# A change to a kernel

A Trainium2 kernel in raw Bass. Each change is traced through the code before it is run; then its result is given, and at the end why.

## The inputs

From the reference program:

~~~python
kernel_name = 'mk_conv_preact_d2_conv_nchw256_4bc721'
~~~

The reference program's inputs, by name, type and shape:

~~~text
x: float32 [8, 256, 64, 64]
L0_conv_w_qkv: float32 [768, 256, 1, 1]
L0_conv_w_dw: float32 [768, 1, 5, 5]
L0_conv_w_pw: float32 [768, 8, 1, 1]
L0_conv_w_proj: float32 [256, 512, 1, 1]
L1_conv_weight: float32 [256, 256, 3, 3]
L1_conv_bias: float32 [256]
~~~

## The kernel

This version passes the check below. Parts that the changes do not touch are left out, as marked.

~~~python
import concourse.bass as bass
from concourse import mybir
from contextlib import ExitStack
C, S = 256, 64
NPIX = S * S
HEADS = 32
D = 8
BLK = 4
POS = BLK * BLK
NBLK = NPIX // POS
GW = S // BLK + 1
GRID = GW * GW
CHUNK = 512
NCH = NPIX // CHUNK
ER = 11
# ... lines 16 to 23 stand in the diff
SA = S0 * SC
SQ = float(NPIX)
# ... lines 26 to 28 left out
f32, f16 = mybir.dt.float32, mybir.dt.float16
# ... lines 30 to 32 left out
def view(t, off, *dims):
    base = t[:]
    return bass.AP(base.tensor, base.offset + off, [list(base.ap[0])] + [list(d) for d in dims])
def dview(t, off, *dims):
    return bass.AP(t.tensor, off, [list(d) for d in dims])
def grid_offset(n):
    py, px = (2 * n) // BLK, (2 * n) % BLK
    ay, ax = (py + 2) % BLK, (px + 2) % BLK
    iy, ix = (py + 2) // BLK, (px + 2) // BLK
    return (ay * BLK + ax) * GRID + iy * GW + ix
class Signal:
    def __init__(self, sem, per, unit=1):
        self.sem, self.per, self.unit = sem, per, unit
    def credit(self, engine):
        engine.sem_inc(self.sem, self.per * self.unit)
    def at(self, b, i):
        return b * (self.per * self.unit) + (self.per + i + 1) * self.unit
# ... lines 50 to 61 left out
    return dict(stat=sb("stat", [128, 2, NCH, 6], f32), aggr=sb("aggr", [128, 2, 2], f32),
                small=sb("small", [128, 10, 2], f32), rs=sb("rs", [128, 2], f32),
                nb=sb("nb", [128, 2], f32), root=sb("root", [128, 2], f32))
# ... lines 65 to 69 left out
def phase_direct(nc, K):
    NB, bank = K.NB, K.bank
    with ExitStack() as st:
        def sb(name, shape, dt):
            return st.enter_context(nc.sbuf_tensor("d_" + name, shape, dt))
        signals = []
        def signal(name, per, unit=1):
            signals.append(Signal(st.enter_context(nc.semaphore("d_" + name)), per, unit))
            return signals[-1]
        wqh = sb("wqh", [128, 2, 768], f16)
        wql = sb("wql", [128, 2, 768], f16)
# ... lines 81 to 87 stand in the diff
        zero = sb("zero", [128, 1], f32)
        A = normalised_attention_tiles(sb, 1)
# ... lines 90 to 95 left out
        after = (ebuf_at[1] + BLK * 2 * EROW) // 2
# ... lines 97 to 105 left out
        zeroed = signal("zeroed", 6)
        const_in, const_done = signal("const_in", 4, 16), signal("const_done", 2)
        taps_in, pad_zeroed, pad_chain = signal("taps_in", 2, 16), signal("pad_zeroed", 2), signal("pad_chain", 1)
        padded, pad_stored = signal("padded", 1), [signal(f"pad_stored{i}", BLK, 16) for i in range(2)]
        x_in = [signal(f"x_in{i}", 1, 16) for i in range(NCH // 2)]
        stats_done = signal("stats_done", 1)
        mean_full, v2_ready, var_full = signal("mean_full", 1), signal("v2_ready", 1), signal("var_full", 1)
        var_ready, root_done, gn_done = signal("var_ready", 1), signal("root_done", 1), signal("gn_done", 1)
# ... lines 114 to 122 stand in the diff
        chain = signal("chain", LINKS)
        bd_ready, bd_full, bdt_done = signal("bd_ready", 2), signal("bd_full", 2), signal("bdt_done", 2)
# ... lines 125 to 131 left out
        def bank_of(kind, i, n=0):
            return {"p": (i * NCH + n) % 3, "o": 3 + 4 * n, "tk": 4 + n % 2, "tv": (6, 2)[n % 2], "den": 4, "rb": 5 + n,
                    "kv": 7, "bd": 7, "we": 7}[kind]
        def ps(key):
# ... lines 136 to 143 stand in the diff
            body(e, 0, False, NB > 1)
            if NB > 2:
# ... lines 146 to 151 left out
        with nc.Block() as block:
            @block.sync
            def _(sp):
                def load_x(b, n):
                    sp.wait_ge(xl_done[0].sem, xl_done[0].at(b - 1, 2 * n + 1))
                    sp.wait_ge(xl_done[1].sem, xl_done[1].at(b - 1, 2 * n + 1))
                    sp.dma_start(X[:, :, 2 * n * CHUNK:2 * (n + 1) * CHUNK],
# ... lines 159 to 171 stand in the diff
                                                    (NPIX, 128), (128 * NPIX, 2), (1, CHUNK)))\
                        .then_inc(xr_in[n % 2].sem, 16)
                def store_o(b, n):
                    sp.wait_ge(o_done.sem, o_done.at(b, 2 * n + 1))
                    sp.dma_start(dview(K.x1a, b * (C * NPIX) + n * CHUNK,
                                       (NPIX, 128), (128 * NPIX, 2), (1, CHUNK)), XR[n % 2][:])\
                        .then_inc(xr_out[n % 2].sem, 16)
                def first(sp):
                    for dst, src in ((K.id32[:], K.ident), (K.mask8[:], K.mask), (K.headsel[:], K.hsel), (K.bias[:], K.b1)):
                        sp.dma_start(dst, src).then_inc(const_in.sem, 16)
# ... lines 182 to 203 left out
                def body(sp, b, attends, more):
# ... lines 205 to 212 left out
                            store_grid(b, i // NCH)
                    for T in range(3, 6):
# ... lines 215 to 221 stand in the diff
                    sp.wait_ge(s.sem, s.at(NB - 1, NCH // 2 - 1))
            @block.gpsimd
            def _(pool):
                def first(pool):
# ... lines 226 to 228 left out
                    for g in G:
                        pool.memset(g[:], 0.0).then_inc(zeroed.sem, 1)
                    for t in TV:
                        pool.memset(t[:], 1.0).then_inc(zeroed.sem, 1)
                    pool.memset(zero[:], 0.0).then_inc(zeroed.sem, 1)
                    pool.wait_ge(zeroed.sem, zeroed.at(0, 5))
                    for n in range(NCH):
                        split_x(0, n, low=False)
                    for at in ebuf_at:
                        pool.memset(view(RF16, at, (1, BLK * 2 * EROW)), 0.0).then_inc(pad_zeroed.sem, 1)
                def attend(b, i):
                    n = i // 2 - 1
                    if i % 2 and 0 <= n < NCH:
                        for t in range(2):
                            pool.wait_ge(qh_done.sem, qh_done.at(b, 2 * n + t))
                            pool.tensor_tensor(A["qhl"][n % 2][:, t, 1, :], A["qf"][n % 2][:, t, :],
                                               A["qhl"][n % 2][:, t, 0, :], ALU.subtract).then_inc(ql_done.sem, 1)
                def split_x(b, n, low=True):
                    pool.wait_ge(xf_done.sem, xf_done.at(b, 2 * n + 1))
                    pool.wait_ge(p_full.sem, p_full.at(b - 1, 5 * NCH + n))
# ... lines 249 to 263 left out
            def _(act):
# ... lines 265 to 267 left out
                def normalise(b, i):
                    n, ct = i // 2, i % 2
                    act.wait_ge(gn_done.sem, gn_done.at(b, 0))
                    act.activation(X[:, ct, cols(n)], X[:, ct, cols(n)], ACT.Identity,
                                   bias=N["nb"][:, ct:ct + 1], scale=N["rs"][:, ct:ct + 1]).then_inc(xf_done.sem, 1)
                def x_high(b, n):
# ... lines 274 to 293 stand in the diff
                        .then_inc(tk_high.sem, 1)
                    act.wait_ge(tv_full.sem, tv_full.at(b, i))
                    act.activation(view(TV[g % 2], 0, (130, n), (1, 128)),
                                   view(ps(("tv", t, g)), 0, (128, n), (1, 128)), ACT.Copy).then_inc(tv_high.sem, 1)
                def copy_bdt(b, t):
                    act.wait_ge(bd_full.sem, bd_full.at(b, t))
                    act.activation(A["BDT"][:], ps(("bd", t))[:, 0:128], ACT.Copy).then_inc(bdt_done.sem, 1)
                def projection_high(b, t):
                    act.wait_ge(we_full.sem, we_full.at(b, t))
                    act.activation(WE[:, t, 0, :], ps(("we", t))[:, 0:256], ACT.Copy).then_inc(we_high.sem, 1)
                def repeat_reciprocals(b, n):
                    act.wait_ge(rd_done.sem, rd_done.at(b, n))
                    act.wait_ge(rb_full.sem, rb_full.at(b, 2 * (n - 2) + 1))
                    act.activation(view(A["rdx"][n % 2], 0, (D, 128), (1, D)), view(A["rden"][n % 2], 0, (1, 128), (0, D)),
                                   ACT.Copy).then_inc(rx_done.sem, 1)
# ... lines 309 to 320 left out
                def attend(b, i):
# ... lines 322 to 324 left out
                    elif i % 2 and 1 <= s <= NCH:
# ... lines 326 to 332 stand in the diff
                        split_transposed(b, 0, g)
                        if more and g == 1:
                            root(b + 1)
# ... lines 336 to 349 stand in the diff
                            copy_bdt(b, 0)
                    projection_high(b, 0)
# ... lines 352 to 358 stand in the diff
                            copy_bdt(b, 1)
# ... lines 360 to 362 left out
            def _(dve):
# ... lines 364 to 390 left out
                def scale_and_offset(b):
# ... lines 392 to 395 left out
                    link(nc.vector.tensor_scalar(small[:, 8, :], small[:, 7, :], -0.5 * SX, 1.5 * SX, ALU.mult, ALU.add))
# ... lines 397 to 399 left out
                def x_low(b, n, ct):
# ... lines 401 to 414 stand in the diff
                        .then_inc(tk_low.sem, 1)
                    dve.wait_ge(tv_high.sem, tv_high.at(b, i))
                    nc.vector.tensor_tensor(view(TV[g % 2], 4 * 130, (130, n), (1, 128)),
                                            view(ps(("tv", t, g)), 0, (128, n), (1, 128)),
                                            view(TV[g % 2], 0, (130, n), (1, 128)), ALU.subtract)\
                        .then_inc(tv_low.sem, 1)
                def averages(b, t):
                    dve.wait_ge(kv_done.sem, kv_done.at(b, t * NG + NG - 1))
# ... lines 423 to 435 left out
                def reciprocals(b, n):
                    dve.wait_ge(den_full.sem, den_full.at(b, n))
                    dve.wait_ge(rd_done.sem, rd_done.at(b, n - 2))
                    nc.vector.tensor_scalar(A["dsum"][n % 2][:], ps(("den", n))[:, 0:128], EPS_ATT * S0 * S0 / NPIX, None,
                                            ALU.add).then_inc(den_read.sem, 1)
# ... lines 441 to 450 left out
                def add_x(b, n):
                    dve.wait_ge(xr_in[n % 2].sem, xr_in[n % 2].at(b, n // 2))
                    for mt in range(2):
                        dve.wait_ge(o_full.sem, o_full.at(b, 2 * n + mt))
                        nc.vector.scalar_tensor_tensor(XR[n % 2][:, mt, :], ps(("o", n, mt))[:], 1.0 / (SQ * S0),
                                                       XR[n % 2][:, mt, :], ALU.mult, ALU.add).then_inc(o_done.sem, 1)
# ... lines 457 to 461 left out
                def pad_kernels(t):
# ... lines 463 to 474 left out
                    if t >= 2:
                        dve.wait_ge(pad_stored[t % 2].sem, pad_stored[t % 2].at(0, BLK * (t // 2) - 1))
# ... lines 477 to 484 left out
                def first(dve):
                    dve.wait_ge(const_in.sem, const_in.at(0, 3))
                    nc.vector.tensor_copy(K.id16[:], K.id32[:]).then_inc(const_done.sem, 1)
                    nc.vector.tensor_scalar(K.gavg[:], K.mask8[:], 1.0 / D, None, ALU.mult).then_inc(const_done.sem, 1)
# ... lines 489 to 491 left out
                    for kt in range(2):
                        nc.vector.scalar_tensor_tensor(wql[:, kt, :], view(RF, kt * 768, (1, 768)), SW, wqh[:, kt, :],
                                                       ALU.mult, ALU.subtract).then_inc(w_low.sem, 1)
# ... lines 495 to 515 left out
                def body(dve, b, attends, more):
# ... lines 517 to 523 stand in the diff
                            stats(b + 1, i - 4)
                        if not attends and i % 3 == 2 and 5 <= i < 23:
                            pad_kernels(i // 3 - 1)
                        if more and i == 20:
                            aggregate()
                        if more and i == 23:
                            group_deviation(b + 1)
                    for g in range(NG):
                        split_transposed(b, 0, g)
                        if more and g == 1:
                            group_variance(b + 1)
                        if more and g == 2:
# ... lines 536 to 550 stand in the diff
                    assert links[1] == LINKS or not more, links
# ... lines 552 to 554 left out
            def _(pe):
# ... lines 556 to 565 left out
                def project(b, T, n):
                    key = ("p", T, n)
# ... lines 568 to 574 stand in the diff
                    for kt in range(2):
                        ins = matmul_pairs(nc, ps(key)[:], (wqh[:, kt, m], wql[:, kt, m]),
                                           (XH[:, kt, cols(n)], XL[:, kt, cols(n)]), kt == 0, kt == 1)
                    ins.then_inc(p_full.sem, 1)
                def transpose(b, t, g):
                    i = t * NG + g
                    for kind, sig in (("tk", tk_full), ("tv", tv_full)):
                        T = 2 * t + (kind == "tv")
# ... lines 583 to 589 stand in the diff
                            pe.wait_ge(den_read.sem, den_read.at(b, -1))
                        elif i == 1:
# ... lines 592 to 602 stand in the diff
                    pe.wait_ge(tv_low.sem, tv_low.at(b, t * NG + g))
                    if g == 0:
# ... lines 605 to 613 stand in the diff
                    ins.then_inc(kv_done.sem, 1)
                def transposed_average(b, t):
                    pe.wait_ge(bd_ready.sem, bd_ready.at(b, t))
                    nc.tensor.transpose(ps(("bd", t))[:, 0:128], A["BD"][:], K.id32[:]).then_inc(bd_full.sem, 1)
# ... lines 618 to 621 left out
                def denominators(b, n):
                    if n == 0:
                        pe.wait_ge(df_ready.sem, df_ready.at(b, 1))
                        pe.wait_ge(q_relu.sem, q_relu.at(b, 15))
                    if n == 0:
                        pe.wait_ge(tk_low.sem, tk_low.at(b, 2 * NG - 2))
# ... lines 628 to 636 left out
                def spread(b, n):
                    pe.wait_ge(rx_done.sem, rx_done.at(b, n))
                    for t in range(2):
                        if n >= 1:
                            pe.wait_ge(qf_done.sem, qf_done.at(b, 2 * (n - 1) + t))
                        elif t == 0:
                            pe.wait_ge(tk_low.sem, tk_low.at(b, 2 * NG - 1))
                        else:
                            pe.wait_ge(tv_low.sem, tv_low.at(b, 2 * NG - 1))
# ... lines 646 to 649 left out
                def output(b, n, following):
                    pe.wait_ge(ql_done.sem, ql_done.at(b, 2 * n + 1))
                    for mt in range(2):
                        if n >= 1:
                            pe.wait_ge(o_done.sem, o_done.at(b, 2 * (n - 1) + mt))
                        elif mt == 0:
                            pe.wait_ge(var_ready.sem, var_ready.at(b + following, 0))
# ... lines 657 to 663 left out
                def first(pe):
                    pe.wait_ge(const_done.sem, const_done.at(0, 1))
                    pe.wait_ge(w_low.sem, w_low.at(0, 1))
# ... lines 667 to 673 stand in the diff
                            group_var(b + 1)
                        if g >= 1:
                            sum_kv(b, t, g - 1)
                    sum_kv(b, t, NG - 1)
                def attend(b, i, following=0):
# ... lines 679 to 707 left out
def phase_conv(nc, K):
    NB, bank, R = K.NB, K.bank, K.R
    PAIRS = NB // 2
    KIND = {"k": 0, "v": 1, "q": 2}
    BLOCKS = S // BLK
    SHIFTS = ((0, 0), (0, 1), (1, 0), (1, 1))
    with ExitStack() as st:
        def sb(name, shape, dt):
            return st.enter_context(nc.sbuf_tensor("c_" + name, shape, dt))
        signals = []
# ... lines 718 to 738 stand in the diff
        kv_full, ms_done, kv_read, r_done = (signal(n, PAIRS) for n in ("kv_full", "ms_done", "kv_read", "r_done"))
        def ps(kind, m):
            return bank[{"k": 0, "v": 2, "q": 4, "kv": 6}[kind] + m % 2]
        def heads(e, body):
            with e.Fori(0, HEADS // 2 - 1) as hp:
                for odd in range(2):
# ... lines 745 to 753 stand in the diff
                def load_kernels(odd, h, kind, again=True):
                    if again:
                        sp.wait_ge(full[kind].sem, full[kind].at(h - 2, PAIRS - 1))
                    for a in range(BLK):
                        sp.dma_start(W5[odd][kind][a * 32:(a + 1) * 32, :],
                                     dview(K.kern5, (KIND[kind] * HEADS + h) * (32 * 2 * EROW) + (BLK - 1 - a) * 4 * D,
# ... lines 760 to 771 stand in the diff
                            sp.wait_ge(done["q"].sem, done["q"].at(h, b // 2))
                        sp.dma_start(dview(K.qconv, h * (D * POS * 2 * NBLK) + b * (2 * 128 * POS * 2 * NBLK),
                                           (2 * NBLK, POS), (POS * 2 * NBLK, D), (1, 2 * NBLK)),
# ... lines 775 to 793 left out
                for s in q_stored:
                    sp.wait_ge(s.sem, s.at(HEADS // 2 - 1, NB - 1))
            @block.gpsimd
            def _(pool):
                for s in signals:
# ... lines 799 to 829 stand in the diff
                        act.wait_ge(full["k"].sem, full["k"].at(h, m))
                        act.activation(view(KT[m % 2], 0, (1, 512)), ps("k", m)[:], ACT.Relu).then_inc(high["k"].sem, 1)
                    def split_v(m):
                        act.wait_ge(full["v"].sem, full["v"].at(h, m))
                        act.activation(view(VT[m % 2], 0, (130, 4), (1, 128)), view(ps("v", m), 0, (128, 4), (1, 128)),
                                       ACT.Copy).then_inc(high["v"].sem, 1)
                    def split_q(m):
                        if m == 0:
                            act.wait_ge(q_stored[odd].sem, q_stored[odd].at(hp, -1))
                        act.wait_ge(full["q"].sem, full["q"].at(h, m))
                        act.activation(view(Q16[odd], 2 * m * 2 * NBLK, (2 * NBLK, 2), (1, NBLK)),
                                       view(ps("q", m), 0, (NBLK, 2), (1, NBLK)), ACT.Relu).then_inc(high["q"].sem, 1)
                    for m in range(PAIRS):
# ... lines 843 to 863 stand in the diff
                        nc.vector.scalar_tensor_tensor(view(KT[m % 2], 512, (1, 512)), ps("k", m)[:], 0.0,
                                                       view(KT[m % 2], 0, (1, 512)), ALU.max, ALU.subtract)\
# ... lines 866 to 872 left out
                    def low_q(m):
                        dve.wait_ge(high["q"].sem, high["q"].at(h, m))
                        dims = ((2 * NBLK, 2), (1, NBLK))
# ... lines 876 to 879 left out
                    def head_sums(m):
# ... lines 881 to 888 left out
                        nc.vector.tensor_reduce(view(R, h * (NB * 9) + 2 * m * 9, (9, 2), (1, 8)),
                                                view(MS, 0, (128, 2), (1, 8), (8, POS)), AX.X, ALU.add).then_inc(r_done.sem, 1)
                    for m in range(PAIRS):
                        low_k(m)
# ... lines 893 to 902 stand in the diff
                def body(pe, hp, odd, h, following):
                    def kernels(kind, dy, dx):
                        return [view(W5[odd][kind], part * TW + (1 - dx) * (TW // 2) + (1 - dy) * 128, (1, 128))
                                for part in range(2)]
# ... lines 907 to 913 stand in the diff
                            for i, (dy, dx) in enumerate(SHIFTS):
                                x = [view(X[odd][kind], ((2 * (2 * m + img) + part) * 2 + dx) * SHIFTED
                                          + (8 * s + dy) * BLOCKS, (1, 128)) for part in range(2)]
                                ins = matmul_pairs(nc, ps(kind, m)[:, u * 128:(u + 1) * 128], x, kernels(kind, dy, dx),
                                                   i == 0, i == 3)
                        ins.then_inc(full[kind].sem, 1)
# ... lines 920 to 926 stand in the diff
                                      (4 * SHIFTED, 2), (1, 256)) for part in range(2)]
                            ins = matmul_pairs(nc, ps(kind, m)[:], kernels(kind, dy, dx), x, i == 0, i == 3)
                        ins.then_inc(full[kind].sem, 1)
# ... lines 930 to 951 left out
def phase_out(nc, K):
    NB, bank, R = K.NB, K.bank, K.R
    PADW = S + 2
    with ExitStack() as st:
        def sb(name, shape, dt):
            return st.enter_context(nc.sbuf_tensor("o_" + name, shape, dt))
        signals = []
        def signal(name, per, unit=1):
            signals.append(Signal(st.enter_context(nc.semaphore("o_" + name)), per, unit))
            return signals[-1]
# ... lines 962 to 976 left out
        gate = sb("gate", [128, 1], f32)
# ... lines 978 to 981 left out
        zeroed = signal("zeroed", 2)
# ... lines 983 to 999 left out
        def bank_of(kind, i, n=0):
            return {"o": n, "c": 2 + i % 2, "den": 4, "rb": 5 + n, "bd": 7, "we": 7}[kind]
        def ps(key):
            return bank[bank_of(*key)]
# ... lines 1004 to 1020 left out
        with nc.Block() as block:
            @block.sync
            def _(sp):
# ... lines 1024 to 1065 left out
            def _(pool):
                def first(pool):
# ... lines 1068 to 1070 left out
                    for t in XQ:
                        pool.memset(t[:], 0.0).then_inc(zeroed.sem, 1)
                def attend(b, par, use, i):
                    def add(n):
# ... lines 1075 to 1082 left out
                    def scaled_q_low(n):
                        for t in range(2):
                            pool.wait_ge(qh_done.sem, qh_done.at(b, 2 * n + t))
                            pool.tensor_tensor(A["qhl"][n % 2][:, t, 1, :], A["qf"][n % 2][:, t, :],
                                               A["qhl"][n % 2][:, t, 0, :], ALU.subtract).then_inc(ql_done.sem, 1)
# ... lines 1088 to 1095 left out
                def second_norm(b, par, former=True):
# ... lines 1097 to 1100 left out
                    for n in range(NCH):
                        pool.tensor_scalar(view(XQ[par], PADW * PADW + (8 * n + 1) * PADW + 1, (PADW, 8), (1, S)),
                                           view(X1[par], NPIX + n * CHUNK, (S, 8), (1, S)),
                                           N["rs"][:, 1:2], N["nb"][:, 1:2], ALU.mult, ALU.add).then_inc(xq_done[1].sem, 1)
                def settle(pool):
                    pool.wait_ge(zeroed.sem, zeroed.at(0, 1))
# ... lines 1107 to 1114 left out
            def _(act):
                def copy_bdt(b, t):
                    act.wait_ge(bd_full.sem, bd_full.at(b, t))
                    act.activation(A["BDT"][:], ps(("bd", t))[:, 0:128], ACT.Copy).then_inc(bdt_done.sem, 1)
# ... lines 1119 to 1164 left out
            def _(dve):
# ... lines 1166 to 1242 left out
                def attend(b, par, use, i):
                    def reciprocals(n):
                        dve.wait_ge(den_full.sem, den_full.at(b, n))
                        dve.wait_ge(rd_done.sem, rd_done.at(b, n - 2))
                        nc.vector.tensor_scalar(A["dsum"][n % 2][:], ps(("den", n))[:, 0:128], EPS_ATT * SA * SA / NPIX, None,
                                                ALU.add).then_inc(den_read.sem, 1)
# ... lines 1249 to 1271 left out
                    if i == 5:
                        dve.wait_ge(out_stored[par].sem, out_stored[par].at(use, -1))
# ... lines 1274 to 1282 left out
                def finish(dve, b, par, use, attends, prepares):
                    links[:] = b, PREPARE_LINKS
                    for i in range(STEPS):
# ... lines 1286 to 1294 left out
                        nc.vector.scalar_tensor_tensor(X1[par][:, mt, cols(n)], CQ[i % 2][:], K.bias[:, mt:mt + 1],
                                                       X1[par][:, mt, cols(n)], ALU.add, ALU.add).then_inc(y_done.sem, 1)
# ... lines 1297 to 1313 left out
            def _(pe):
                def transposed_average(b, t):
                    pe.wait_ge(bd_ready.sem, bd_ready.at(b, t))
                    pe.wait_ge(we_low.sem, we_low.at(b, t - 1))
                    nc.tensor.transpose(ps(("bd", t))[:, 0:128], A["BD"][:], K.id32[:]).then_inc(bd_full.sem, 1)
# ... lines 1319 to 1415 left out
def build(nc, NB, xp, wqkvT, dwf, pwT, wpT, w1T, b1, ident, mask, hsel, zsel, out, scratch=None, upto=3):
    K = Space()
# ... lines 1418 to 1424 stand in the diff
    with ExitStack() as st:
        def sb(name, shape, dt):
            return st.enter_context(nc.sbuf_tensor(name, shape, dt))
        K.id32 = sb("id32", [128, 128], f32)
        K.id16 = sb("id16", [128, 128], f16)
        K.mask8 = sb("mask8", [128, 128], f32)
        K.gavg = sb("gavg", [128, 128], f32)
        K.headsel = sb("headsel", [128, 16], f32)
        K.bias = sb("bias", [128, 2], f32)
        K.bank = [st.enter_context(nc.psum_tensor(f"bank{i}", [128, 512], f32)) for i in range(8)]
# ... lines 1435 to 1476 left out
~~~

## The check

Each version is built for the chip and then run in the instruction-level simulator with its race detector on. The run must end, and the outputs must be finite and agree with the reference within bounds. A version can fail by a data race, a semaphore race, a deadlock, NaN or inf, wrong values, a read of memory that it has not written, or a refusal by the build. The simulator fills memory that was never written with NaN and refuses most reads of bytes that still belong to an earlier tile.

## Change 1, to the kernel above

~~~diff
--- before.py
+++ after.py
@@ -16,8 +16,8 @@
 EHALF = ER * 4 * D
 EROW = 2 * EHALF
 TW = 8 * 8 * D
-PART = 37 * 128
-NG = 10
+NG = 9
+GRIDS = POS * GRID
 SX, SW = 2.0, 8.0
 S0 = SX * SW
 SC = 4.0
@@ -81,7 +81,7 @@
         X = sb("X", [128, 2, NPIX], f32)
         XH = sb("XH", [128, 2, NPIX], f16)
         XL = sb("XL", [128, 2, NPIX], f16)
-        G = [sb(f"G{i}", [128, 2 * PART], f16) for i in range(3)]
+        G = [sb(f"G{i}", [128, GRIDS], f32) for i in range(3)]
         RF = sb("RF", [128, 2, NPIX], f32)
         TV = [sb(f"TV{i}", [128, 2 * 4 * 130], f16) for i in range(2)]
         XR = [sb(f"XR{i}", [128, 2, CHUNK], f32) for i in range(2)]
@@ -114,9 +114,9 @@
         xf_done = signal("xf_done", 16)
         xn_done = [signal(f"xn_done{i}", NCH) for i in range(2)]
         xl_done = [signal(f"xl_done{i}", NCH) for i in range(2)]
-        p_full, g_high, g_done = signal("p_full", 48), signal("g_high", 48), signal("g_done", 48)
+        p_full, g_done = signal("p_full", 48), [signal(f"g_done{i}", 24) for i in range(2)]
         q_relu = signal("q_relu", 16)
-        g_stored = [signal(f"g_stored{i}", 4, 16) for i in range(3)]
+        g_stored = [signal(f"g_stored{i}", 2, 16) for i in range(3)]
         tk_full, tv_full = signal("tk_full", 2 * NG), signal("tv_full", 2 * NG)
         tk_high, tv_high, tk_low, tv_low = (signal(n, 2 * NG) for n in ("tk_high", "tv_high", "tk_low", "tv_low"))
         kv_done = signal("kv_done", 2 * NG)
@@ -136,8 +136,8 @@
             return bank[bank_of(*key)]
         def cols(n):
             return slice(n * CHUNK, (n + 1) * CHUNK)
-        def units(g):
-            return min(4, PART // 128 - 4 * g)
+        def wait_grid(e, b, c):
+            e.wait_ge(g_done[c % 2].sem, g_done[c % 2].at(b, c // 2))
         ATTEND = 2 * (NCH + 2)
         def images(e, first, body, attend):
             first(e)
@@ -159,13 +159,12 @@
                                  dview(K.xp, b * (C * NPIX) + 2 * n * CHUNK, (NPIX, 128), (128 * NPIX, 2), (1, 2 * CHUNK)))\
                         .then_inc(x_in[n].sem, 16)
                 def store_grid(b, T):
-                    sp.wait_ge(g_done.sem, g_done.at(b, T * NCH + NCH - 1))
+                    wait_grid(sp, b, T * NCH + NCH - 2)
+                    wait_grid(sp, b, T * NCH + NCH - 1)
                     place = (T % 2) * 2 + T // 2 if T < 4 else T
-                    for part in range(2):
-                        sp.dma_start(dview(K.grids, (b * 6 + place) * (128 * POS * 2 * GRID) + part * GRID,
-                                           (POS * 2 * GRID, 128), (2 * GRID, POS), (1, GRID)),
-                                     view(G[T % 3], part * PART, (GRID, POS), (1, GRID)))\
-                            .then_inc(g_stored[T % 3].sem, 16)
+                    sp.dma_start(dview(K.grids, place * (128 * POS * NB * GRID) + b * GRID,
+                                       (POS * NB * GRID, 128), (NB * GRID, POS), (1, GRID)),
+                                 view(G[T % 3], 0, (GRID, POS), (1, GRID))).then_inc(g_stored[T % 3].sem, 16)
                 def load_xr(b, n):
                     sp.wait_ge(xr_out[n % 2].sem, xr_out[n % 2].at(b, n // 2 - 1))
                     sp.dma_start(XR[n % 2][:], dview(K.xp, b * (C * NPIX) + n * CHUNK,
@@ -215,7 +214,7 @@
                         store_grid(b, T)
                 images(sp, first, body, attend)
                 for s in g_stored:
-                    sp.wait_ge(s.sem, s.at(NB - 1, 3))
+                    sp.wait_ge(s.sem, s.at(NB - 1, 1))
                 for s in pad_stored:
                     sp.wait_ge(s.sem, s.at(0, 3 * BLK - 1))
                 for s in xr_out:
@@ -274,20 +273,21 @@
                     act.wait_ge(xf_done.sem, xf_done.at(b, 2 * n))
                     act.wait_ge(p_full.sem, p_full.at(b - 1, 5 * NCH + n))
                     act.activation(XH[:, 0, cols(n)], X[:, 0, cols(n)], ACT.Copy).then_inc(xn_done[0].sem, 1)
-                def split_qkv(b, T, n):
+                def write_grid(b, T, n):
                     act.wait_ge(p_full.sem, p_full.at(b, T * NCH + n))
-                    if n == 0:
-                        act.wait_ge(g_stored[T % 3].sem, g_stored[T % 3].at(b, 2 * (T // 3) - 1))
-                        if T < 3:
-                            act.wait_ge(zeroed.sem, zeroed.at(0, 4))
                     if T >= 4:
                         act.wait_ge(qf_done.sem, qf_done.at(b, -1))
                         act.activation(RF[:, T - 4, cols(n)], ps(("p", T, n))[:], ACT.Relu).then_inc(q_relu.sem, 1)
-                    act.activation(view(G[T % 3], grid_offset(n), (GRID, 2), (GW, 16), (1, 16)),
-                                   view(ps(("p", T, n)), 0, (256, 2), (16, 16), (1, 16)), ACT.Copy)\
-                        .then_inc(g_high.sem, 1)
+                    if n == 0:
+                        act.wait_ge(g_stored[T % 3].sem, g_stored[T % 3].at(b, T // 3 - 1))
+                        if T < 3:
+                            act.wait_ge(zeroed.sem, zeroed.at(0, 4))
+                    if n % 2 == 0:
+                        act.activation(view(G[T % 3], grid_offset(n), (GRID, 2), (GW, 16), (1, 16)),
+                                       view(ps(("p", T, n)), 0, (256, 2), (16, 16), (1, 16)), ACT.Copy)\
+                            .then_inc(g_done[0].sem, 1)
                 def split_transposed(b, t, g):
-                    i, n = t * NG + g, units(g)
+                    i, n = t * NG + g, 4
                     act.wait_ge(kv_done.sem, kv_done.at(b, i - 2))
                     act.wait_ge(tk_full.sem, tk_full.at(b, i))
                     act.activation(TK[:, g % 2, 0, 0:n * 128], ps(("tk", t, g))[:, 0:n * 128], ACT.Relu)\
@@ -326,7 +326,7 @@
                         scaled_q_high(b, s - 1)
                 def body(act, b, attends, more):
                     for i in range(3 * NCH):
-                        split_qkv(b, i // NCH, i % NCH)
+                        write_grid(b, i // NCH, i % NCH)
                         if attends and i < ATTEND:
                             attend(b - 1, i)
                     for g in range(NG):
@@ -336,14 +336,14 @@
                         if more and g >= 4:
                             normalise(b + 1, g - 4)
                     for n in range(NCH):
-                        split_qkv(b, 3, n)
+                        write_grid(b, 3, n)
                         if more:
                             normalise(b + 1, n + 6)
                     if not attends:
                         for s in pad_stored:
                             act.wait_ge(s.sem, s.at(0, 3 * BLK - 1))
                     for n in range(NCH):
-                        split_qkv(b, 4, n)
+                        write_grid(b, 4, n)
                         if more and n < 2:
                             normalise(b + 1, n + 14)
                         if n == 4:
@@ -352,7 +352,7 @@
                     for g in range(NG):
                         split_transposed(b, 1, g)
                     for n in range(NCH):
-                        split_qkv(b, 5, n)
+                        write_grid(b, 5, n)
                         if more:
                             x_high(b + 1, n)
                         if n == 4:
@@ -401,14 +401,20 @@
                     dve.wait_ge(xn_done[ct].sem, xn_done[ct].at(b, n))
                     nc.vector.tensor_tensor(XL[:, ct, cols(n)], X[:, ct, cols(n)], XH[:, ct, cols(n)], ALU.subtract)\
                         .then_inc(xl_done[ct].sem, 1)
-                def split_qkv(b, T, n):
-                    dve.wait_ge(g_high.sem, g_high.at(b, T * NCH + n))
-                    off, dims = grid_offset(n), ((GRID, 2), (GW, 16), (1, 16))
-                    nc.vector.tensor_tensor(view(G[T % 3], off + PART, *dims),
-                                            view(ps(("p", T, n)), 0, (256, 2), (16, 16), (1, 16)),
-                                            view(G[T % 3], off, *dims), ALU.subtract).then_inc(g_done.sem, 1)
+                def write_grid(b, T, n):
+                    if n % 2:
+                        dve.wait_ge(p_full.sem, p_full.at(b, T * NCH + n))
+                        if n == 1:
+                            dve.wait_ge(g_stored[T % 3].sem, g_stored[T % 3].at(b, T // 3 - 1))
+                            if T < 3:
+                                dve.wait_ge(zeroed.sem, zeroed.at(0, 4))
+                        if T >= 4:
+                            dve.wait_ge(q_relu.sem, q_relu.at(b, (T - 4) * NCH + n))
+                        nc.vector.tensor_copy(view(G[T % 3], grid_offset(n), (GRID, 2), (GW, 16), (1, 16)),
+                                              view(ps(("p", T, n)), 0, (256, 2), (16, 16), (1, 16)))\
+                            .then_inc(g_done[1].sem, 1)
                 def split_transposed(b, t, g):
-                    i, n = t * NG + g, units(g)
+                    i, n = t * NG + g, 4
                     dve.wait_ge(tk_high.sem, tk_high.at(b, i))
                     nc.vector.scalar_tensor_tensor(TK[:, g % 2, 1, 0:n * 128], ps(("tk", t, g))[:, 0:n * 128], 0.0,
                                                    TK[:, g % 2, 0, 0:n * 128], ALU.max, ALU.subtract)\
@@ -517,7 +523,7 @@
                     links[:] = b, 0
                     for i in range(3 * NCH):
                         T, n = i // NCH, i % NCH
-                        split_qkv(b, T, n)
+                        write_grid(b, T, n)
                         if attends and i < ATTEND:
                             attend(b - 1, i)
                         if more and 4 <= i < 20:
@@ -536,15 +542,15 @@
                             scale_and_offset(b + 1)
                     averages(b, 0)
                     for n in range(NCH):
-                        split_qkv(b, 3, n)
+                        write_grid(b, 3, n)
                     for n in range(NCH):
-                        split_qkv(b, 4, n)
+                        write_grid(b, 4, n)
                     projection_low(b, 0)
                     for g in range(NG):
                         split_transposed(b, 1, g)
                     averages(b, 1)
                     for n in range(NCH):
-                        split_qkv(b, 5, n)
+                        write_grid(b, 5, n)
                         if more:
                             x_low(b + 1, n, 0)
                     projection_low(b, 1)
@@ -568,7 +574,7 @@
                     if T == 0:
                         pe.wait_ge(xl_done[0].sem, xl_done[0].at(b, n))
                         pe.wait_ge(xl_done[1].sem, xl_done[1].at(b, n))
-                    pe.wait_ge(g_done.sem, g_done.at(b, T * NCH + n - 3))
+                    wait_grid(pe, b, T * NCH + n - 3)
                     if T in (3, 5) and n < 3:
                         pe.wait_ge(tv_low.sem, tv_low.at(b, (T - 1) // 2 * NG - 1))
                     m = slice(T * 128, (T + 1) * 128)
@@ -583,7 +589,7 @@
                         if kind == "tv" and i == 0:
                             pe.wait_ge(qf_done.sem, qf_done.at(b, -1))
                         elif kind == "tv" and g == 1:
-                            pe.wait_ge(g_done.sem, g_done.at(b, (3 + 2 * t) * NCH - 1))
+                            wait_grid(pe, b, (23, 38)[t])
                         elif kind == "tv":
                             pe.wait_ge(tv_low.sem, tv_low.at(b, i - 2))
                         elif i == 0:
@@ -592,11 +598,9 @@
                             pe.wait_ge(qf_done.sem, qf_done.at(b, -2))
                         else:
                             pe.wait_ge(tk_low.sem, tk_low.at(b, i - 2))
-                        for u in range(units(g)):
-                            for part in range(2):
-                                ins = nc.tensor.matmul(ps((kind, t, g))[:, u * 128:(u + 1) * 128],
-                                                       view(G[T % 3], part * PART + (4 * g + u) * 128, (1, 128)),
-                                                       K.id16[:], start=part == 0, stop=part == 1)
+                        for u in range(4):
+                            ins = nc.tensor.transpose(ps((kind, t, g))[:, u * 128:(u + 1) * 128],
+                                                      G[T % 3][:, (4 * g + u) * 128:(4 * g + u + 1) * 128], K.id32[:])
                         ins.then_inc(sig.sem, 1)
                 def sum_kv(b, t, g):
                     pe.wait_ge(tk_low.sem, tk_low.at(b, t * NG + g))
@@ -605,9 +609,9 @@
                         pe.wait_ge(we_low.sem, we_low.at(b, t - 1))
                         pe.wait_ge(o_done.sem, o_done.at(b, -1))
                     kv = ps(("kv", t))
-                    for u in range(units(g)):
+                    for u in range(4):
                         kh, kl = (TK[:, g % 2, part, u * 128:(u + 1) * 128] for part in range(2))
-                        begin, end = g == 0 and u == 0, g == NG - 1 and u == units(g) - 1
+                        begin, end = g == 0 and u == 0, g == NG - 1 and u == 3
                         nc.tensor.matmul(kv[:, 0:129], kh, view(TV[g % 2], u * 130, (1, 129)), start=begin, stop=False)
                         nc.tensor.matmul(kv[:, 0:128], kh, view(TV[g % 2], (4 + u) * 130, (1, 128)), start=False, stop=False)
                         ins = nc.tensor.matmul(kv[:, 0:129], kl, view(TV[g % 2], u * 130, (1, 129)), start=False, stop=end)
@@ -667,7 +671,8 @@
                     group_mean(0, alone=True)
                     group_var(0)
                 def pair(b, t, more=False):
-                    pe.wait_ge(g_done.sem, g_done.at(b, (2 * t + 1) * NCH + NCH - 1))
+                    wait_grid(pe, b, (2 * t + 1) * NCH + NCH - 2)
+                    wait_grid(pe, b, (2 * t + 1) * NCH + NCH - 1)
                     for g in range(NG):
                         transpose(b, t, g)
                         if more and g == 1:
@@ -718,21 +723,19 @@
         def signal(name, per, unit=1):
             signals.append(Signal(st.enter_context(nc.semaphore("c_" + name)), per, unit))
             return signals[-1]
-        P = [{k: sb(f"P{k}{i}", [128, NB, 2 * GRID], f16) for k in KIND} for i in range(2)]
+        P = [{k: sb(f"P{k}{i}", [128, NB, GRID], f32) for k in KIND} for i in range(2)]
         W5 = [{k: sb(f"W5{k}{i}", [128, 2 * TW], f16) for k in KIND} for i in range(2)]
         Q16 = [sb(f"Q16{i}", [128, NB, 2, NBLK], f16) for i in range(2)]
         KT = [sb(f"KT{i}", [128, 2, 4, 128], f16) for i in range(2)]
         VT = [sb(f"VT{i}", [128, 2, 4, 130], f16) for i in range(2)]
-        gate = sb("gate", [128, 2], f32)
         MS = sb("MS", [128, 2, 128], f32)
         SHIFTED = GW * BLOCKS
         X = [{k: sb(f"X{k}{i}", [128, NB, 2, 2, SHIFTED], f16) for k in KIND} for i in range(2)]
-        p_in = [{k: signal(f"p_in_{k}{i}", NB, 16) for k in KIND} for i in range(2)]
+        p_in = [{k: signal(f"p_in_{k}{i}", 1, 16) for k in KIND} for i in range(2)]
         w_in = [{k: signal(f"w_in_{k}{i}", BLK, 16) for k in KIND} for i in range(2)]
         q_stored = [signal(f"q_stored{i}", NB, 16) for i in range(2)]
-        zeroed = signal("zeroed", 3)
-        gated = signal("gated", 1)
-        dense = {k: signal(f"{k}_dense", 2 * PAIRS) for k in KIND}
+        zeroed = signal("zeroed", 2)
+        dense, split = ({k: signal(f"{k}_{n}", 4) for k in KIND} for n in ("dense", "split"))
         full = {k: signal(f"{k}_full", PAIRS) for k in KIND}
         high = {k: signal(f"{k}_high", PAIRS) for k in KIND}
         done = {k: signal(f"{k}_done", PAIRS) for k in KIND}
@@ -745,9 +748,13 @@
                     body(e, hp, odd, 2 * hp + odd, True)
             for odd in range(2):
                 body(e, HEADS // 2 - 1, odd, HEADS - 2 + odd, odd == 0)
-        def rows_of_blocks(kind, odd, m, dx):
-            raw = view(P[odd][kind], 2 * m * 2 * GRID + dx, (GRID, 4), (GW, GW), (1, BLOCKS))
-            return view(X[odd][kind], (2 * m * 4 + dx) * SHIFTED, (2 * SHIFTED, 4), (BLOCKS, GW), (1, BLOCKS)), raw
+        def rows_of_blocks(kind, odd, i, part):
+            half, dx = i // 2, i % 2
+            return view(X[odd][kind], ((half * 4 * 2 + part) * 2 + dx) * SHIFTED,
+                        (4 * SHIFTED, 4), (BLOCKS, GW), (1, BLOCKS))
+        def grid_rows(kind, odd, i):
+            half, dx = i // 2, i % 2
+            return view(P[odd][kind], half * 4 * GRID + dx, (GRID, 4), (GW, GW), (1, BLOCKS))
         with nc.Block() as block:
             @block.sync
             def _(sp):
@@ -760,12 +767,10 @@
                                            (2 * EROW, 32), (EHALF, 4), (1, TW // 2))).then_inc(w_in[odd][kind].sem, 16)
                 def load_grids(odd, h, kind, again=True):
                     if again:
-                        sp.wait_ge(dense[kind].sem, dense[kind].at(h - 2, 2 * PAIRS - 1))
-                    for b in range(NB):
-                        sp.dma_start(P[odd][kind][:, b, :],
-                                     dview(K.grids, (KIND[kind] * HEADS + h) * (D * POS * 2 * GRID)
-                                           + b * (6 * 128 * POS * 2 * GRID),
-                                           (2 * GRID, POS), (POS * 2 * GRID, D), (1, 2 * GRID)))                            .then_inc(p_in[odd][kind].sem, 16)
+                        sp.wait_ge(split[kind].sem, split[kind].at(h - 2, 3))
+                    sp.dma_start(P[odd][kind][:], dview(K.grids, (KIND[kind] * HEADS + h) * (D * POS * NB * GRID),
+                                                        (NB * GRID, POS), (POS * NB * GRID, D), (1, NB * GRID)))\
+                        .then_inc(p_in[odd][kind].sem, 16)
                 def store(odd, h):
                     for b in range(NB):
                         if b % 2 == 0:
@@ -799,31 +804,26 @@
                     s.credit(pool)
                 for t in VT:
                     pool.memset(t[:], 1.0).then_inc(zeroed.sem, 1)
-                pool.memset(gate[:], 0.0).then_inc(zeroed.sem, 1)
-                pool.wait_ge(zeroed.sem, zeroed.at(0, 2))
-                def lay_dense(odd, use, former, h):
-                    pool.wait_ge(p_in[odd]["v"].sem, p_in[odd]["v"].at(use, NB - 1))
-                    pool.wait_ge(full["v"].sem, full["v"].at(former, PAIRS - 1))
-                    pool.wait_ge(gated.sem, gated.at(h, -1))
-                    pool.tensor_tensor(gate[:, 1:2], gate[:, 0:1], gate[:, 0:1], ALU.add).then_inc(gated.sem, 1)
-                    for m in range(PAIRS):
-                        for dx in range(2):
-                            dst, raw = rows_of_blocks("v", odd, m, dx)
-                            pool.tensor_copy(dst, raw).then_inc(dense["v"].sem, 1)
+                def rows_low(kind, odd, h):
+                    for i in range(4):
+                        pool.wait_ge(dense[kind].sem, dense[kind].at(h, i))
+                        pool.tensor_tensor(rows_of_blocks(kind, odd, i, 1), grid_rows(kind, odd, i),
+                                           rows_of_blocks(kind, odd, i, 0), ALU.subtract).then_inc(split[kind].sem, 1)
                 def body(pool, hp, odd, h, following):
                     if following:
-                        lay_dense(1 - odd, hp + odd, h - 1, h + 1)
-                lay_dense(0, 0, -1, 0)
+                        rows_low("v", 1 - odd, h + 1)
+                        rows_low("q", 1 - odd, h + 1)
+                rows_low("v", 0, 0)
+                rows_low("q", 0, 0)
                 heads(pool, body)
             @block.scalar
             def _(act):
-                def lay_dense(odd, use, former, m):
-                    if m == 0:
-                        act.wait_ge(p_in[odd]["k"].sem, p_in[odd]["k"].at(use, NB - 1))
-                        act.wait_ge(full["k"].sem, full["k"].at(former, PAIRS - 1))
-                    for dx in range(2):
-                        dst, raw = rows_of_blocks("k", odd, m, dx)
-                        act.activation(dst, raw, ACT.Copy).then_inc(dense["k"].sem, 1)
+                def rows_high(kind, odd, use, former):
+                    act.wait_ge(p_in[odd][kind].sem, p_in[odd][kind].at(use, 0))
+                    act.wait_ge(full[kind].sem, full[kind].at(former, PAIRS - 1))
+                    for i in range(4):
+                        act.activation(rows_of_blocks(kind, odd, i, 0), grid_rows(kind, odd, i), ACT.Copy)\
+                            .then_inc(dense[kind].sem, 1)
                 def body(act, hp, odd, h, following):
                     def split_k(m):
                         act.wait_ge(kv_full.sem, kv_full.at(h, m - 2))
@@ -843,21 +843,18 @@
                         split_k(m)
                         split_v(m)
                         split_q(m)
-                        if following:
-                            lay_dense(1 - odd, hp + odd, h - 1, m)
-                for m in range(PAIRS):
-                    lay_dense(0, 0, -1, m)
+                        if following and m < 3:
+                            rows_high("vqk"[m], 1 - odd, hp + odd, h - 1)
+                for kind in "kvq":
+                    rows_high(kind, 0, 0, -1)
                 act.wait_ge(zeroed.sem, zeroed.at(0, 1))
                 heads(act, body)
             @block.vector
             def _(dve):
-                def lay_dense(odd, use, former, m):
-                    if m == 0:
-                        dve.wait_ge(p_in[odd]["q"].sem, p_in[odd]["q"].at(use, NB - 1))
-                        dve.wait_ge(full["q"].sem, full["q"].at(former, PAIRS - 1))
-                    for dx in range(2):
-                        dst, raw = rows_of_blocks("q", odd, m, dx)
-                        nc.vector.tensor_copy(dst, raw).then_inc(dense["q"].sem, 1)
+                def rows_low(odd, h, i):
+                    dve.wait_ge(dense["k"].sem, dense["k"].at(h, i))
+                    nc.vector.tensor_tensor(rows_of_blocks("k", odd, i, 1), grid_rows("k", odd, i),
+                                            rows_of_blocks("k", odd, i, 0), ALU.subtract).then_inc(split["k"].sem, 1)
                 def body(dve, hp, odd, h, following):
                     def low_k(m):
                         dve.wait_ge(high["k"].sem, high["k"].at(h, m))
@@ -893,10 +890,11 @@
                         low_v(m)
                         low_q(m)
                         head_sums(m)
-                        if following:
-                            lay_dense(1 - odd, hp + odd, h - 1, m)
-                for m in range(PAIRS):
-                    lay_dense(0, 0, -1, m)
+                        if following and m >= 2:
+                            rows_low(1 - odd, h + 1, 2 * m - 4)
+                            rows_low(1 - odd, h + 1, 2 * m - 3)
+                for i in range(4):
+                    rows_low(0, 0, i)
                 heads(dve, body)
             @block.tensor
             def _(pe):
@@ -907,7 +905,7 @@
                     def conv_blocks(kind, m):
                         if m == 0:
                             pe.wait_ge(w_in[odd][kind].sem, w_in[odd][kind].at(hp, BLK - 1))
-                        pe.wait_ge(dense[kind].sem, dense[kind].at(h, 2 * m + 1))
+                        pe.wait_ge(split[kind].sem, split[kind].at(h, m // 2 * 2 + 1))
                         pe.wait_ge(done[kind].sem, done[kind].at(h, m - 2))
                         for u in range(4):
                             img, s = u // 2, u % 2
@@ -920,7 +918,7 @@
                     def conv_channels(kind, m):
                         if m == 0:
                             pe.wait_ge(w_in[odd][kind].sem, w_in[odd][kind].at(hp, BLK - 1))
-                        pe.wait_ge(dense[kind].sem, dense[kind].at(h, 2 * m + 1))
+                        pe.wait_ge(split[kind].sem, split[kind].at(h, m // 2 * 2 + 1))
                         pe.wait_ge(done[kind].sem, done[kind].at(h, m - 2))
                         for i, (dy, dx) in enumerate(SHIFTS):
                             x = [view(X[odd][kind], ((2 * 2 * m + part) * 2 + dx) * SHIFTED + dy * BLOCKS,
@@ -1418,7 +1416,7 @@
     K.NB, K.out = NB, out
     K.xp, K.wqkvT, K.dwf, K.pwT, K.wpT, K.w1T, K.b1 = xp, wqkvT, dwf, pwT, wpT, w1T, b1
     K.ident, K.mask, K.hsel, K.zsel = ident, mask, hsel, zsel
-    shapes = dict(grids=([NB, 6, 128, POS * 2 * GRID], f16), kern5=([6 * 16, BLK, D, 2 * EROW], f16),
+    shapes = dict(grids=([6, 128, POS, NB * GRID], f32), kern5=([6 * 16, BLK, D, 2 * EROW], f16),
                   x1a=([NB, 2, 128, NPIX], f32), qconv=([NB, 2, 128, POS * 2 * NBLK], f16))
     made = scratch or {name: nc.dram_tensor(name, shape, dt).ap() for name, (shape, dt) in shapes.items()}
     K.grids, K.kern5, K.x1a, K.qconv = (made[n] for n in ("grids", "kern5", "x1a", "qconv"))
~~~

### Trace

1. Hunks in order.
 - Constants: `PART` goes, `NG` 10 to 9, `GRIDS = POS * GRID` = 16*289 = 4624.
 - `G` becomes [128, 4624] f32 instead of two f16 parts.
 - Signals: `g_high` goes, `g_done` becomes two semaphores of 24 each, `g_stored` per 4 to 2.
 - `units` goes, `wait_grid` comes. `store_grid` is one DMA. The final `g_stored` wait uses index 1.
 - Scalar `write_grid` takes even chunks, vector `write_grid` odd chunks. `split_transposed` uses n = 4.
 - Scalar and vector bodies call the new names; the other lines of those loops stay.
 - PE: `project` waits, transposes with `K.id32`, `sum_kv` bounds, `pair` waits.
 - Convolution: `P` f32, `p_in` per 1, `gate` and `gated` removed, `dense` and `split` with 4 each, rows split high (scalar) and low (vector for k, gpsimd for v and q).
 - DRAM `grids` becomes [6, 128, 16, NB*289] f32.

2. `NG` and coverage. NCH = 4096/512 = 8. Nine groups of four units read columns 0..4607 of 4624. Are the last 16 needed? They are position a = 15 (ay = ax = 3), in-grid offsets 273..288, so iy = 16 and ix = 1..16. By `grid_offset`, iy comes from (py + 2)//4 = 0 or 1 plus rows 0..15; for ay = 3, py = 1 and iy runs 0..15. Row 16 is padding that stays at the memset zero. Zero keys and values add nothing to kv or to the ones column, so dropping them is exact.

3. Space. A `G` tile was 2*4736*2 = 18944 bytes and is now 4624*4 = 18496 bytes. `P` holds NB*1156 bytes per partition both ways. Nothing grows there.

4. `wait_grid` arithmetic. Chunks c = T*8 + n run 0..47, even on `g_done[0]`, odd on `g_done[1]`, 24 each. For c = -3, Python gives c%2 = 1 and c//2 = -2, which is index 22 of the former image, chunk 45. In image 0 the target is 24 - 2 + 1 = 23, below the credit of 24. Apart from the credit, each semaphore has one incrementing engine.

5. PSUM banks of "p": (8T + n)%3. Can two engines meet in one bank? Chunks c and c+1 differ in bank, and PE writes c only after c-3 is done. For T >= 4 the scalar engine also reads odd chunks for `RF`; vector waits `q_relu.at(b, (T - 4) * NCH + n)` first, so the reads are ordered and `g_done[1]` comes after both. For bank 2, `(23, 38)[t]`: 23%3 = 2 and 38%3 = 2, the last bank-2 chunks before each pair. Closed.

6. Reuse of `G`. T = 3 overwrites G[0]. Both writers come after their `split_transposed(b, 0, g)`, whose waits on `tk_full` (scalar) and `tk_high` (vector) follow the PE reads, and both wait `g_stored[T % 3].at(b, T // 3 - 1)`. T = 0 of the next image waits index -1, the store of T = 3. The zeroing is awaited by both with `zeroed.at(0, 4)`. Closed.

7. Transposes: f32 input, f32 identity, f32 PSUM output. The Trainium skill's PSUM page says a transpose writes the input dtype uncast. `K.id32` reached SBUF before `const_done`, which PE awaits. Legal.

8. Loops that run over `NG` with fixed indices. Scalar body:
 `for g in range(NG):` ... `if more and g >= 4: normalise(b + 1, g - 4)`
 then `normalise(b + 1, n + 6)` for n in 0..7, then `if more and n < 2: normalise(b + 1, n + 14)`.
 With NG = 10: g = 4..9 gives 0..5, then 6..13, then 14 and 15, which is sixteen. With NG = 9: g = 4..8 gives 0..4, then 6..13, then 14 and 15, which is fifteen. Index 5, chunk n = 2 with ct = 1, is never normalised for image b + 1.

9. Is the count needed? `xf_done = signal("xf_done", 16)`, raised once per `normalise`. `split_x` on gpsimd waits `xf_done.at(b, 2 * n + 1)`. For b = 1, n = 7 the target is 16 + 16 + 15 + 1 = 48. Available: credit 16, image 0's sixteen, image 1's fifteen, total 47. Could another line supply the missing one? The printed calls in the body already made exactly sixteen with NG = 10, and the passing code needs no seventeenth, so no left-out call fills index 5.

10. Can a later image's `normalise` release it? Those calls stand in the scalar body of image 1, behind `write_grid(1, T, n)`, which waits `p_full`. PE's `project(1, 0, 7)` waits both `xl_done.at(1, 7)`. The ct = 1 half comes from gpsimd's `split_x`, which is stuck on 48. So scalar stops at `p_full` for chunk 7 before reaching any `normalise(2, ...)`. The cycle closes.

11. Does something fail before? Earlier waits on `xf_done` in image 1 are met by the intended normalisation or a later one, so they are conservative; no race arises. Chunk 2 of ct = 1 stays unnormalised, a wrong value, but the run does not reach its end. More than one image is run: the convolution handles image pairs, so `NB > 1` holds and `more` is true for image 0.

12. Other NG uses include vector acts at g == 1, 2 and PE at g == 1, all below 9. `kv_done.at(b, t * NG + NG - 1)` follows NG.

13. Convolution. i = 2*half + dx; `conv_*` waits `split` index 1, 1, 3, 3 for m = 0..3, covering both dx of its half. The high rows wait `full` of the former use, the low rows wait `dense`, and `load_grids` waits all four `split`. The indexing `half * 4` fits eight images. No fault seen.

14. Weighing: the grid rewrite itself holds, but the shortened loop drops one of sixteen `xf_done` increments per following image. On every schedule gpsimd waits for 48 with 47 available, and PE, scalar and vector queue up behind it. The forecast is a hang in the first phase, at the start of the second image.

Verdict before the run: it deadlocks (chance of passing: 3 in 100).

### Result

The version deadlocked.

~~~text
DeadlockException: Deadlock detected!
simulate(): machine quiescent with 9 timeline(s) still parked — deadlock:
  Core 0: PE waits for PL, PL waits for ACT, ACT waits for PE.
  The program has branches, so an instruction said to be still to come may never run.
  Core 0: PE is stuck at I-4476 (RegisterAlu, just before kernel.py:67): d_ql_done (Sem157) is 16 and must be >= 18. PL I-568 (TensorTensor, kernel.py:243) would add 1, but comes 6 instructions after I-552, where PL is stuck; 47 more instructions would add to it.
  Core 0: PL is stuck at I-552 (EventSemaphore, just before kernel.py:248): d_xf_done (Sem123) is 47 and must be >= 48. ACT I-1389 (Activation, kernel.py:270) would add 1, but comes 92 instructions after I-1200, where ACT is stuck; 14 more instructions would add to it.
  Core 0: ACT is stuck at I-1200 (Activation, kernel.py:286): d_p_full (Sem128) is 102 and must be >= 103. PE I-4335 (Matmult, kernel.py:69) adds 1 on each pass of its loop, and PE is stuck in that loop at I-4476; 95 more instructions would add to it.
  Core 0: DVE is stuck at I-2582 (TensorScalarPtr, kernel.py:461): d_o_full (Sem158) is 16 and must be >= 17. PE I-4483 (Matmult, kernel.py:69) would add 1, but comes 6 instructions after I-4476, where PE is stuck; 47 more instructions would add to it.
  Core 
~~~

## Trying a fix

Step 8 found it and step 9 counted it: `NG` at 9 drops `normalise` index 5, so PL at I-552 sees `d_xf_done` at 47, not 48. Starting the first run at `g >= 3` restores indices 0 to 5 and leaves later offsets alone.

~~~diff
--- before.py
+++ after.py
@@ -334,6 +334,6 @@
                         if more and g == 1:
                             root(b + 1)
-                        if more and g >= 4:
-                            normalise(b + 1, g - 4)
+                        if more and g >= 3:
+                            normalise(b + 1, g - 3)
                     for n in range(NCH):
                         write_grid(b, 3, n)
~~~

Indices 0..5, 6..13 and 14..15 make sixteen increments. The first `normalise` now waits for `gn_done` at g = 3; the vector engine calls `scale_and_offset` at g = 2, so no cycle appears. With odd `NG`, `kv_done.at(b, i - 2)` no longer names the same buffer at g = 0, but `tk_full` follows the last `sum_kv` in PE order. The convolution, not yet reached, is the main remaining risk. Chance of passing: 84 in 100.

The patched version passed the check.

The run confirms that the missing increment was what stopped the first phase, and that the later phases complete; it was not run on a chip. The patch cures the fault: sixteen calls, chunk 2 of `ct` 1 included. It gives up no part of the change. Offsets `n + 5`, and `n + 13` with `n < 3`, in the two later loops would fill the same indices. That the earlier start closes no cycle rests in part on left-out lines, those where `scale_and_offset` raises `gn_done`, and the order of the two `pair` calls on PE is left out too; the run bears both out.

## Why change 1 failed

The deciding rule is the code's own semaphore count. `xf_done` has `per` 16, and `at(b, i)` assumes that each image raises it exactly sixteen times, so one call lost from a loop leaves the last wait of the image one short.

Before the change, `NG = 10` made six calls at `g >= 4`, which joined without a gap to the fixed offsets `n + 6` and `n + 14`. Nothing tied those offsets to `NG`.

A chip would hang too: the Trainium skill (Debugging Trainium Hangs) names unsatisfiable semaphore waits as a usual cause. Not run there.

The trace in hindsight. The forecast was right, decided by steps 8 and 9.

Step 10 is false in "scalar stops at `p_full` for chunk 7". The value awaited is 103, and 48 + 48 + c + 1 = 103 gives c = 6. The cycle does not close through `project(1, 0, 7)`: PE was already parked on `ql_done` (16, needing 18) in `output(0, 0)`, for image 0's attention, and the increments it needs come after Pool's stuck wait. Step 10 also rests on left-out lines for the `ct` 1 half of `split_x`.

The result settles the doubt of step 9 whether an unseen call fills index 5: none does. The convolution of step 13, which the deadlocked run did not reach, ran in the patched version and passed.

To carry over. When a loop count such as `NG` shrinks, recount every job that rides on that loop by a fixed index offset, and compare the total increments with the semaphore's `per` and its last wait.
